# A change to a kernel

A Trainium2 kernel in raw Bass. Each change is traced through the code before it is run; then its result is given, and at the end why.

## The inputs

From the reference program:

~~~python
kernel_name = 'mk_hybrid_d1_jaxref_r8_04bc92'
~~~

The reference program's inputs, by name, type and shape:

~~~text
L0_attn_a_x: float32 [4, 1024, 128]
L0_attn_a_W_q: float32 [128, 64]
L0_attn_a_W_k: float32 [128, 64]
L0_attn_a_W_v: float32 [128, 64]
L0_attn_a_W_o: float32 [64, 128]
L0_attn_b_time_decay: float32 [128]
L0_attn_b_time_mix_k: float32 [128]
L0_attn_b_time_mix_v: float32 [128]
L0_attn_b_time_mix_r: float32 [128]
L0_attn_b_Wk: float32 [128, 128]
L0_attn_b_Wv: float32 [128, 128]
L0_attn_b_Wr: float32 [128, 128]
L0_attn_b_Wo: float32 [128, 128]
L0_ffn_router_W: float32 [128, 8]
L0_ffn_router_b: float32 [8]
L0_ffn_W1: float32 [8, 128, 512]
L0_ffn_b1: float32 [8, 512]
L0_ffn_W2: float32 [8, 512, 128]
L0_ffn_b2: float32 [8, 128]
~~~

## The kernel

This version passes the check below. Parts that the changes do not touch are left out, as marked.

~~~python
from contextlib import ExitStack
import concourse.bass as bass
from concourse import mybir
ALU = mybir.AluOpType
ACT = mybir.ActivationFunctionType
F32 = mybir.dt.float32
BF16 = mybir.dt.bfloat16
I32 = mybir.dt.int32
AX_X = mybir.AxisListType.X
P = 128
GT = 4
EPS = 1e-5
ROUND = 16582912.0
NB = 3
ND = 16
NW = 8
RW = 132
RSTD = P
MEAN = P + 1
GATE = P + 2
IDC = P + 3
NOWHERE = 65536
# ... lines 23 to 29 stand in the diff
    if n > 0:
        eng.wait_ge(sem, n)
def batch_of(batches, g):
    return next(b for b, groups in enumerate(batches) if g in groups)
def batch_ending(batches, g):
    return next((b for b, groups in enumerate(batches) if groups[-1] == g), None)
def hybrid_block(nc, x, w_q, w_k, w_v, w_o, time_decay, mix_v, mix_r, rw_v, rw_r, rw_o,
                 router_w, router_b, w1b, w2, b2, out):
    B, T, D = x.shape
    H = w_q.shape[1]
    E, _, W1C = w1b.shape
    DF = w2.shape[1]
    assert D == P and 2 * H == P
    TOK = B * T
    NT = TOK // P
    NG = NT // GT
    assert T // P // GT == 2
    assert NORM_BATCHES[-1][-1] == ROUTE_BATCHES[-1][-1] == NG - 1
    C = DF // P
    ST = NT + E - 1
    GW = GT * P
    YC = P + 1 + E
    VC = H + E
    KC = VC + H
    LASTB = len(ROUTE_BATCHES) - 1
    LASTG = NG - 1
    for b, slots in STAGES[:-1]:
        before_it = sum(n for last, n in STAGES if last < b)
        assert (before_it + slots - 1) * P < (ROUTE_BATCHES[b][-1] + 1) * GW - E * (P - 1)
    assert sum(slots for _, slots in STAGES) == ST and STAGES[-1][0] == LASTB
    CAP = TOK + P
    CAPT = CAP // P
    SPARE = E - 1
# ... lines 63 to 70 left out
    with ExitStack() as ctx:
# ... lines 72 to 77 left out
        bank0 = psum("bank0", [P, 512])
# ... lines 79 to 82 left out
        bank = [bank0, pair1[:, 0], pair1[:, 1], bank3, pair4[:, 0], pair4[:, 1], pair6[:, 0], pair6[:, 1]]
        mix_pair = [pair1, pair4]
        ident = sb("ident", [P, P])
        center = sb("center", [P, P])
        causal = sb("causal", [P, P])
        before = sb("before", [P, P], BF16)
# ... lines 89 to 114 left out
        w2s = sb("w2s", [P, E, C, D])
# ... lines 116 to 154 left out
        posb = [sb(f"posb{b}", [P, GT * len(groups) + 1, E]) for b, groups in enumerate(ROUTE_BATCHES)]
# ... lines 156 to 173 left out
        xsn = [sb(f"xsn{b}", [P, D]) for b in range(NB)]
        xsT = [sb(f"xsT{b}", [P, P]) for b in range(NB)]
        w1s = [sb(f"w1s{b}", [P, W1C]) for b in range(NW)]
        hT = [sb(f"hT{b}", [P, C, P]) for b in range(NB)]
# ... lines 178 to 187 left out
        s_w2 = sem("s_w2")
# ... lines 189 to 192 left out
        BOTH = "st1 rs1 xn xT xTe st2 rs2 lead oh pos posb place xnew lgs".split()
        AS = {n: sem(f"a_{n}") for n in BOTH + ("qkp vp rel v phi z zq kvT kv scores am upd state o oe y "
                                                "dmax rden lold lnew").split()}
# ... lines 196 to 208 left out
        s_w1 = [sem(f"s_w1_{b}") for b in range(NW)]
        s_sct = [sem(f"s_sct{b}") for b in range(ND)]
        s_xsn = sem("s_xsn")
        s_xsT = sem("s_xsT")
        s_xsTe = sem("s_xsTe")
        s_hA = sem("s_hA")
        s_hD = sem("s_hD")
# ... lines 216 to 219 left out
        s_ys = sem("s_ys")
        def stage_of_batch(b):
            return next(s for s, (last, _) in enumerate(STAGES) if b <= last)
        def stage_slots(s):
            first = sum(n for _, n in STAGES[:s])
            return range(first, first + STAGES[s][1])
        def stage_of_slot(i):
            return next(s for s in range(len(STAGES)) if i in stage_slots(s))
        def rows_of_stage(s):
            return GT * sum(len(groups) for b, groups in enumerate(ROUTE_BATCHES) if stage_of_batch(b) == s)
# ... lines 230 to 252 left out
        def _(sp):
# ... lines 254 to 261 left out
            for l in range(2):
# ... lines 263 to 272 left out
                if l == 0:
# ... lines 274 to 277 left out
                    sp.dma_start(b2b[:].rearrange("p e d -> p (e d)"),
                                 b2.rearrange("e d -> (e d)").rearrange("(o n) -> o n", o=1).to_broadcast([P, E * D])
                                 ).then_inc(s_w2, 16)
                    for e in range(E):
                        sp.dma_start(w2s[:, e], w2[e].rearrange("(c f) d -> f c d", c=C)).then_inc(s_w2, 16)
# ... lines 283 to 301 left out
        def _(pool):
            nc.gpsimd.memset(neg_half[:], -0.5)
            nc.gpsimd.memset(ident[:], 0.0)
# ... lines 305 to 307 left out
            nc.gpsimd.affine_select(out=ident[:], in_=ident[:], compare_op=ALU.not_equal, fill=1.0, base=0,
# ... lines 309 to 311 left out
            def late_constants():
# ... lines 313 to 330 left out
                for s, (_, slots) in enumerate(STAGES):
                    first = stage_slots(s)[0]
                    nc.gpsimd.iota(slot_i[:, first:first + slots], pattern=[[1, slots]], base=0,
# ... lines 334 to 351 left out
            def row_scales(S, b):
                groups = ROUTE_BATCHES[b]
# ... lines 354 to 360 left out
                p = g % 2
                pool.wait_ge(AS["z"], g + 1)
                pool.wait_ge(AS["phi"], g + 1)
                after(pool, AS["y"], g - 1)
                nc.gpsimd.tensor_tensor(op[p][0:H, :], zT[p][:], qk[p][0:H, :], ALU.mult).then_inc(AS["zq"], 1)
            def old_logits(g):
                pool.wait_ge(AS["kv"], g + 1)
                pool.wait_ge(AS["rs1"], 3 * (batch_of(NORM_BATCHES, g) + 1))
                nc.gpsimd.tensor_tensor(lold[:, tiles(g)], kv[g % 2][:, :, H:VC], per_tile(std1[:, tiles(g)], GT),
                                        ALU.mult).then_inc(AS["lold"], 1)
            def rows_ready(l, S, g):
                b = batch_of(ROUTE_BATCHES, g)
                pool.wait_ge(S["xnew"], g + 1)
                pool.wait_ge(S["rs2"], 2 * (b + 1))
                pool.wait_ge(s_gate[l], 2 * (b + 1))
                pool.wait_ge(S["place"], b + 1)
            def send_tile(l, t):
                b = batch_of(ROUTE_BATCHES, t // GT)
                pool.indirect_dma_start(sorted_rows[l], bass.IndirectOffsetOnAxis(ap=place[:, t:t + 1], axis=0),
                                        rows[:, t, :], None).then_inc(s_sent[l][stage_of_batch(b)], 16)
            def send(l, S, g, half=None):
                if half != 1:
                    rows_ready(l, S, g)
                for t in range(g * GT + (GT // 2 if half == 1 else 0), (g + 1) * GT - (GT // 2 if half == 0 else 0)):
                    send_tile(l, t)
            def scatter(l, i):
                b = i % ND
                pool.wait_ge(s_ys, l * ST + i + 1)
                pool.indirect_dma_start(x_new[l], bass.IndirectOffsetOnAxis(ap=xs[b][:, IDC:IDC + 1].bitcast(I32),
                                                                            axis=0),
                                        ys[b][:], None, bounds_check=TOK - 1, oob_is_err=False
                                        ).then_inc(s_sct[b], 16)
# ... lines 393 to 399 stand in the diff
                pool.indirect_dma_start(x_new[0], bass.IndirectOffsetOnAxis(ap=pad[:, IDC:IDC + 1].bitcast(I32), axis=0),
                                        pad[:, 0:P], None, bounds_check=TOK - 1, oob_is_err=False
                                        ).then_inc(s_sent[0][0], 16)
            scales(AS, 0)
            late_constants()
            for b in range(1, len(NORM_BATCHES) - 1):
                scales(AS, b)
            first_indirect()
            for k in range(NG + 1):
                if k == 2:
                    scales(AS, len(NORM_BATCHES) - 1)
                if (b := batch_ending(ROUTE_BATCHES, k - 3)) is not None:
                    row_scales(AS, b)
                if 0 <= k - 1 < NG:
                    z_dot_q(k - 1)
                if k - 4 >= 0:
                    send(0, AS, k - 4, 0)
                if 0 <= k - 1 < NG:
                    old_logits(k - 1)
                if k - 4 >= 0:
                    send(0, AS, k - 4, 1)
            send(0, AS, 5)
            row_scales(AS, LASTB)
            experts(0)
            for b in range(3):
                scales(BS, b)
            for k in range(NG + 1):
                if k == 1:
                    scales(BS, 3)
                    scales(BS, 4)
                if (b := batch_ending(ROUTE_BATCHES, k - 2)) is not None:
                    row_scales(BS, b)
                if k - 3 >= 0:
                    send(1, BS, k - 3)
            row_scales(BS, LASTB)
            experts(1)
        @block.scalar
        def _(act):
# ... lines 438 to 457 left out
            def evac_xT(S, g, read):
                act.wait_ge(S["xT"], g + 1)
                after(act, S[read], g - 1)
                nc.scalar.copy(xnT[g % 2][:], bank[0][:]).then_inc(S["xTe"], 1)
            def lexp(l, S, b):
                t = span(ROUTE_BATCHES[b])
# ... lines 464 to 468 left out
                nc.scalar.activation(ex[:], bank[1][:], ACT.Exp)
                nc.scalar.activation(rl[:], bank[1][:], ACT.Relu).then_inc(AS["rel"], 1)
            def evac_v(g):
                act.wait_ge(AS["vp"], g + 1)
                after(act, AS["kvT"], g - 1)
                nc.scalar.copy(vT[g % 2][:], bank[2][0:VC, :]).then_inc(AS["v"], 1)
            def evac_kv(g):
                act.wait_ge(AS["kvT"], g + 1)
                after(act, AS["o"], g - 1)
                after(act, AS["lold"], g - 1)
                nc.scalar.copy(kv[g % 2][:, :, VC:KC], bank[1][:, 0:GT * H].rearrange("p (j c) -> p j c", j=GT))
                nc.scalar.copy(kv[g % 2][:, :, 0:VC], bank[3][:, 0:GT * VC].rearrange("p (j c) -> p j c", j=GT)
                               ).then_inc(AS["kv"], 1)
            def evac_o(g):
                act.wait_ge(AS["o"], g + 1)
                after(act, AS["y"], g - 1)
                nc.scalar.copy(op[g % 2][H:P, :], bank[5][H:P, :]).then_inc(AS["oe"], 1)
            def output_weights():
                act.wait_ge(s_wc_pe, 2)
                nc.scalar.copy(woT[:], bank[3][:, 0:H]).then_inc(s_wc_act, 1)
                act.wait_ge(s_wc_pe, 3)
                nc.scalar.copy(wox[H:P, D + 1:YC], bank[3][H:P, H:H + E]).then_inc(s_wc_act, 1)
            def load_w1(l, i):
                after(act, s_rA, l * ST + i - NW + 1)
                after(act, s_rD, l * ST + i - NW + 1)
                act.wait_ge(s_etab[l], 2 * (stage_of_slot(i) + 1))
                e = act.value_load(etab[0:1, i:i + 1], min_val=0, max_val=E - 1)
                act.dma_start(w1s[i % NW][:], w1b[bass.ds(e, 1)].rearrange("o d f -> (o d) f")
                              ).then_inc(s_w1[i % NW], 16)
            def attn_slot(k):
                if k < NG:
                    phi_parts(k)
# ... lines 501 to 508 stand in the diff
                    norm(AS, k + 2)
                if k < NG:
                    evac_v(k)
                if 0 <= k - 1 < NG:
                    evac_o(k - 1)
# ... lines 514 to 521 stand in the diff
                src = mix_pair[g % 2][:].rearrange("t b (j w d) -> t b j w d", j=2, w=2)
                for i in range(2):
                    last = nc.scalar.activation(sg[:, 2 * i:2 * i + 2], src[:, i, :, 1], ACT.Tanh, scale=0.5)
                last.then_inc(BS["sig"], 1)
            def evac_x2T(g):
                act.wait_ge(BS["x2T"], g + 1)
                after(act, BS["logits"], g - 1)
                nc.scalar.copy(x2T[g % 2][:], bank[3][:]).then_inc(BS["x2Te"], 1)
            def mix_slot(k):
                if k + 1 < NG:
                    evac_xT(BS, k + 1, "mix")
                if 0 <= k - 1 < NG:
                    gates_of_mix(k - 1)
                if k + 2 < NG:
# ... lines 536 to 555 stand in the diff
                    for c in range(on_act(i)):
                        last = nc.scalar.activation(hT[i % NB][:, c], bank[2 + i % 2][:, c * P:(c + 1) * P], ACT.Relu,
# ... lines 558 to 567 stand in the diff
                    if i + 1 < ST:
# ... lines 569 to 576 stand in the diff
            nc.scalar.copy(wc[:], bank[1][:, 0:3 * H + E]).then_inc(s_wc_act, 1)
            evac_xT(AS, 0, "vp")
            norm(AS, 1)
            for k in range(NG + 1):
                attn_slot(k)
                if k == 0:
                    output_weights()
                if k == 1:
                    act.wait_ge(s_wmix, 16 * 6)
                    nc.scalar.activation(edec[:], vec[:, 0:1], ACT.Exp).then_inc(s_decay, 1)
                    act.wait_ge(s_decay, 1)
                    nc.scalar.activation(decay[:], edec[:], ACT.Exp, scale=-1.0).then_inc(s_decay, 1)
            experts(0)
            norm(BS, 0)
            evac_xT(BS, 0, "mix")
            norm(BS, 1)
            for k in range(NG + 1):
                mix_slot(k)
            experts(1)
        @block.vector
        def _(dve):
            def moments(S, w, g):
                done = S[("st1", "st2")[w - 1]]
                stats = (stats1, stats2)[w - 1]
                for t in range(g * GT, (g + 1) * GT):
                    last = nc.vector.bn_stats(stats[:, t], val(t))
                last.then_inc(done, 1)
                dve.wait_ge(done, 2 * g + 1)
                for t in range(g * GT, (g + 1) * GT):
                    to = mv1[:, t] if w == 1 else rows[:, t, MEAN:MEAN + 2]
                    last = nc.vector.bn_aggr(to, stats[:, t])
                last.then_inc(done, 1)
            def first_moments(l, g):
                dve.wait_ge(s_x_in[g], 16 * (l + 1))
                moments((AS, BS)[l], 1, g)
            def choose(l, S, b, half=None):
                t = span(ROUTE_BATCHES[b])
                n = GT * len(ROUTE_BATCHES[b])
# ... lines 615 to 618 left out
                    ins.then_inc(s_route[l], 1)
                    dve.wait_ge(s_route[l], done[0])
                rev = rev8[:].unsqueeze(1).to_broadcast([P, n, E])
                if half != 1:
                    logits_of(l, S, b, t, n, step)
                if half != 0:
                    argmax_of(S, b, t, n, rev, step)
            def logits_of(l, S, b, t, n, step):
                dve.wait_ge(S["rs2"], 2 * (b + 1))
                if l == 0:
                    dve.wait_ge(AS["lold"], ROUTE_BATCHES[b][-1] + 1)
                    step(nc.vector.tensor_tensor(lsum[:, t], lnew[:, t], lold[:, t], ALU.add))
                    sums = lsum[:, t]
                elif b == LASTB:
                    dve.wait_ge(S["lnew"], 1)
                    sums = lnew[:, t]
                else:
                    dve.wait_ge(S["logits"], ROUTE_BATCHES[b][-1] + 1)
                    sums = bank[6][:, 0:n * E].rearrange("p (j e) -> p j e", e=E)
                nc.vector.tensor_tensor(ls[:, t], sums, per_tile(column(RSTD, t), n), ALU.mult
                                        ).then_inc(S["lgs"], 1)
                dve.wait_ge(S["lgs"], b + 1)
                step(nc.vector.tensor_tensor(lg[:, t], ls[:, t], rtb[:].unsqueeze(1).to_broadcast([P, n, E]),
                                             ALU.add))
                step(nc.vector.tensor_reduce(mx[:, t], lg[:, t], AX_X, ALU.max))
            def argmax_of(S, b, t, n, rev, step):
                nc.vector.tensor_tensor(ld[:, t], lg[:, t], per_tile(mx[:, t], n), ALU.subtract
                                        ).then_inc(S["lead"], 1)
                dve.wait_ge(S["lead"], b + 1)
                step(nc.vector.scalar_tensor_tensor(out=rv[:, t], in0=ld[:, t], scalar=0.0, in1=rev,
                                                    op0=ALU.is_equal, op1=ALU.mult))
                step(nc.vector.tensor_reduce(top[:, t], rv[:, t], AX_X, ALU.max))
                nc.vector.tensor_tensor(oh[:, t], rev, per_tile(top[:, t], n), ALU.is_equal).then_inc(S["oh"], 1)
# ... lines 652 to 658 stand in the diff
                                        so_far.unsqueeze(1).to_broadcast([P, n + 1, E]), ALU.add
                                        ).then_inc(S["posb"], 1)
                dve.wait_ge(S["posb"], 2 * b + 1)
                nc.vector.tensor_tensor(pick[:, t], posb[b][:, 0:n], oh[:, t], ALU.mult).then_inc(S["posb"], 1)
                dve.wait_ge(s_le[l], b + 1)
                nc.vector.tensor_reduce(sm[:, t], le[:, t], AX_X, ALU.add).then_inc(s_gate[l], 1)
                dve.wait_ge(S["posb"], 2 * b + 2)
                with nc.allow_low_precision(reason="whole numbers below 2**24"):
                    nc.vector.tensor_reduce(place[:, t], pick[:, t], AX_X, ALU.add).then_inc(S["place"], 1)
                dve.wait_ge(s_gate[l], 2 * b + 1)
                nc.vector.reciprocal(column(GATE, t), sm[:, t]).then_inc(s_gate[l], 1)
                if b == LASTB:
                    nc.vector.tensor_copy(ends[:], posb[b][0:1, n]).then_inc(s_ends[l], 1)
            outs = pair6[:, :, 0:2 * YC].rearrange("p b (j c) -> p b j c", c=YC)
            def by_bank(a):
                return a.rearrange("p (b j) -> p b j", b=2)
            def denominators(g):
                t = tiles(g)
                dve.wait_ge(AS["y"], g + 1)
                nc.vector.tensor_scalar(by_bank(dmax[:, t]), outs[:, :, :, D], 1e-6, None, ALU.max
                                        ).then_inc(AS["dmax"], 1)
                dve.wait_ge(AS["dmax"], g + 1)
                nc.vector.reciprocal(rden[:, t], dmax[:, t]).then_inc(AS["rden"], 1)
            def add_attention(g):
                t = tiles(g)
                dve.wait_ge(AS["rden"], g + 1)
                nc.vector.tensor_tensor(lnew[:, t].rearrange("p (b j) e -> p b j e", b=2), outs[:, :, :, D + 1:YC],
                                        by_bank(rden[:, t]).unsqueeze(3).to_broadcast([P, 2, 2, E]), ALU.mult
                                        ).then_inc(AS["lnew"], 1)
                for j in range(GT):
                    v = val(g * GT + j)
                    last = nc.vector.scalar_tensor_tensor(out=v, in0=outs[:, j // 2, j % 2, 0:D],
                                                          scalar=rden[:, g * GT + j:g * GT + j + 1], in1=v,
# ... lines 692 to 721 left out
            def last_attn_slot():
                denominators(LASTG - 1)
                mask_scores(LASTG)
                slot_table(0, 0, (0, 1, 2))
                add_state(LASTG)
                placed(0, AS, LASTB - 2)
                add_attention(LASTG - 1)
                choose(0, AS, LASTB - 1)
            def attn_slot(k):
# ... lines 731 to 736 left out
                if (b := batch_ending(ROUTE_BATCHES, k - 4)) is not None and b < LASTB - 1:
# ... lines 738 to 742 left out
                if (b := batch_ending(ROUTE_BATCHES, k - 3)) is not None and b < LASTB:
                    choose(0, AS, b)
                if 0 <= k - 2 < NG:
                    dve.wait_ge(AS["xnew"], k - 1)
                    moments(AS, 2, k - 2)
# ... lines 748 to 774 left out
            def mix_slot(k):
# ... lines 776 to 779 left out
                if (b := batch_ending(ROUTE_BATCHES, k - 3)) is not None and b < LASTB:
                    placed(1, BS, b)
                if k == NG - 1:
                    slot_table(1, 0, (0, 1, 2))
                if (b := batch_ending(ROUTE_BATCHES, k - 2)) is not None and b < LASTB:
                    choose(1, BS, b)
                if 0 <= k - 1 < LASTG - 1:
                    dve.wait_ge(BS["xnew"], k)
                    moments(BS, 2, k - 1)
# ... lines 789 to 793 left out
            def keep_logits():
                t = span(ROUTE_BATCHES[LASTB])
                dve.wait_ge(BS["logits"], NG)
                nc.vector.tensor_copy(lnew[:, t], bank[6][:, 0:GT * len(ROUTE_BATCHES[LASTB]) * E].rearrange(
# ... lines 798 to 802 left out
            def slot_table(l, s, parts):
                n = [sum(TABLE_STEPS) * s + (0, 2, 5)[s] + sum(TABLE_STEPS[:parts[0]])]
                final = s == len(STAGES) - 1
                b, count = STAGES[s]
                where = stage_slots(s)
                i = slice(where[0], where[0] + count)
# ... lines 809 to 812 left out
                def per_slot(a):
                    return a.unsqueeze(1).to_broadcast([1, count, E])
                if 0 in parts:
                    so_far = posb[b][0:1, GT * len(ROUTE_BATCHES[b])]
# ... lines 817 to 825 left out
                if 1 in parts:
                    nc.vector.tensor_tensor(past[:, i], slot_i[:, i].unsqueeze(2).to_broadcast([1, count, E]),
# ... lines 828 to 839 left out
                if 3 in parts:
                    step(nc.vector.tensor_scalar(cover[:, s, 1:E + 1], cumt[:, s], float(count), None, ALU.min))
# ... lines 842 to 863 left out
                last.then_inc(s_setup_dve, 1)
            def experts(l):
                def norm_rows(i):
                    b = i % ND
                    dve.wait_ge(s_xs[b], dmas(l, i, ND))
                    after(dve, s_xsT, l * ST + i - NB + 1)
                    nc.vector.tensor_scalar(xsn[i % NB][:], xs[b][:, 0:D], xs[b][:, MEAN:MEAN + 1],
                                            xs[b][:, RSTD:RSTD + 1], ALU.subtract, ALU.mult).then_inc(s_xsn, 1)
                def hidden(i):
                    b = i % ND
                    e = dve.value_load(etab[0:1, i:i + 1], min_val=0, max_val=E - 1)
                    dve.wait_ge(s_xsn, l * ST + i + 1)
                    nc.vector.scalar_tensor_tensor(out=xs[b][:, 0:D],
                                                   in0=b2b[:, bass.ds(e, 1), :].rearrange("p o d -> p (o d)"),
                                                   scalar=xs[b][:, GATE:GATE + 1], in1=xs[b][:, 0:D],
                                                   op0=ALU.mult, op1=ALU.add).then_inc(s_pre, 1)
                    dve.wait_ge(s_hD, l * ST + i + 1)
                    after(dve, s_ye, l * ST + i - NB + 1)
                    for c in range(on_act(i), C):
                        f = (c - on_act(i)) * P
                        last = nc.vector.tensor_scalar(hT[i % NB][:, c], bank[4 + i % 2][:, f:f + P],
                                                       w1s[i % NW][:, DF + c:DF + c + 1], 0.0, ALU.add,
                                                       ALU.max)
                    last.then_inc(s_rD, 1)
                def add_y(i):
                    b = i % ND
                    dve.wait_ge(s_ye, l * ST + i + 1)
                    dve.wait_ge(s_pre, l * ST + i + 1)
                    after(dve, s_sct[b], dmas(l, i, ND) - 16)
                    nc.vector.scalar_tensor_tensor(out=ys[b][:], in0=bank[6 + i % 2][:, 0:P],
                                                   scalar=xs[b][:, GATE:GATE + 1], in1=xs[b][:, 0:D],
                                                   op0=ALU.mult, op1=ALU.add).then_inc(s_ys, 1)
# ... lines 896 to 913 stand in the diff
                    if i + 1 < ST:
# ... lines 915 to 931 stand in the diff
            nc.vector.memset(wox[:], 0.0).then_inc(s_zeroed, 1)
            dve.wait_ge(s_zeroed, 1)
            nc.vector.memset(wox[0:H, D:D + 1], 1.0).then_inc(s_zeroed, 1)
            nc.vector.memset(sc[0][:, 0:1], 0.0)
            nc.vector.memset(gone[:], 0.0)
            nc.vector.memset(cover[:], 0.0)
            for g in range(6):
                first_moments(0, g)
            dve.wait_ge(s_const, 2)
            whole_tiles()
            dve.wait_ge(s_rtb, 16)
            for k in range(NG):
                attn_slot(k)
            last_attn_slot()
            experts(0)
            for g in range(3):
                first_moments(1, g)
            dve.wait_ge(s_decay, 2)
            scan_mix(0)
            first_moments(1, 3)
            for k in range(NG + 1):
                mix_slot(k)
            experts(1)
        @block.tensor
        def _(pe):
            def weights():
                pe.wait_ge(s_const, 1)
                pe.wait_ge(s_wattn, 16 * 4)
                nc.tensor.matmul(bank[1][:, 0:3 * H + E], center[:], wraw[:], start=True, stop=True
                                 ).then_inc(s_wc_pe, 1)
            def output_weights():
                pe.wait_ge(s_wo, 16 * 2)
                nc.tensor.transpose(bank[3][:, 0:H], wo_lo[:], ident[0:H, 0:H]).then_inc(s_wc_pe, 1)
# ... lines 965 to 967 left out
            def transpose_x(S, g):
                pe.wait_ge(S["xn"], g + 1)
                after(pe, S["xTe"], g)
                for j in range(GT):
                    last = nc.tensor.transpose(bank[0][:, j * P:(j + 1) * P], xn[g % 2][:, j], ident[:])
                last.then_inc(S["xT"], 1)
            def count(S, b, to):
                t = span(ROUTE_BATCHES[b])
                n = GT * len(ROUTE_BATCHES[b])
                pe.wait_ge(S["oh"], b + 1)
                after(pe, S["posb"], 2 * b - 1)
                nc.tensor.matmul(to[:, 0:n * E], before[:], oh[:, t].rearrange("p j e -> p (j e)"), start=True,
                                 stop=False, skip_group_check=True)
                for j in range(n):
                    o = oh[:, t.start + j:t.start + j + 1].to_broadcast([P, n - j, E])
                    last = nc.tensor.matmul(to[:, E * (j + 1):E * (n + 1)].rearrange("p (i e) -> p i e", e=E),
                                            ones_bf[:], o, start=False, stop=(j == n - 1), skip_group_check=True)
                last.then_inc(S["pos"], 1)
# ... lines 986 to 993 left out
            def project_v(g):
                after(pe, AS["v"], g)
                counted = [b for b, groups in enumerate(ROUTE_BATCHES) if groups[-1] + 4 <= g]
                after(pe, AS["posb"], 2 * len(counted) - 1)
# ... lines 998 to 1008 left out
            def turn_kv(g):
# ... lines 1010 to 1014 left out
                for j in range(GT):
                    t = slice(j * P, (j + 1) * P)
                    nc.tensor.transpose(bank[1][:, j * H:(j + 1) * H], qk[p][H:P, t], ident[H:P, H:P])
                for j in range(GT):
                    t = slice(j * P, (j + 1) * P)
                    last = nc.tensor.transpose(bank[3][:, j * VC:(j + 1) * VC], vT[p][:, t], ident[0:VC, 0:VC])
# ... lines 1021 to 1027 left out
                    last = nc.tensor.matmul(bank[5][0:H, H * j:H * n].rearrange("v (i k) -> v i k", k=H),
                                            kv[p][:, j, 0:H], kv[p][:, j:j + 1, VC:KC].to_broadcast([P, n - j, H]),
                                            start=(j == 0), stop=(j == n - 1))
                last.then_inc(AS["upd"], 1)
            def read_intra(g):
                p = g % 2
                pe.wait_ge(AS["am"], g + 1)
                after(pe, AS["oe"], g)
                for j in range(GT):
                    t = slice(j * P, (j + 1) * P)
                    nc.tensor.matmul(bank[5][H:P, t], kv[p][:, j, VC:KC], am[:, j], start=(j == 0), stop=False,
                                     skip_group_check=True)
            def read_inter(g):
                p = g % 2
                pe.wait_ge(AS["state"], g + 1)
                for j in range(GT):
                    if p == 0 and j == 0:
                        continue
                    t = slice(j * P, (j + 1) * P)
                    before_t = state[p][:, j - 1] if j > 0 else state[0][:, GT - 1]
                    last = nc.tensor.matmul(bank[5][H:P, t], before_t, qk[p][0:H, t], start=False,
                                            stop=(j == GT - 1), skip_group_check=True)
                last.then_inc(AS["o"], 1)
            def project_out(g):
                p = g % 2
                pe.wait_ge(AS["oe"], g + 1)
                pe.wait_ge(AS["zq"], g + 1)
                after(pe, AS["xnew"], g)
                after(pe, AS["lnew"], g)
                if g == 0:
                    pe.wait_ge(s_setup_dve, 3)
                    pe.wait_ge(s_wc_act, 3)
                for j in range(GT):
# ... lines 1061 to 1066 stand in the diff
                if (b := batch_ending(ROUTE_BATCHES, k - 4)) is not None and b < LASTB - 1:
                    pe.wait_ge(AS["v"], k)
                    count(AS, b, bank[2])
                if 0 <= k - 2 < NG:
                    project_out(k - 2)
                if 0 <= k - 1 < NG:
                    score(k - 1)
                    turn_kv(k - 1)
                if k + 1 < NG:
                    transpose_x(AS, k + 1)
                if 0 <= k - 1 < NG:
                    updates(k - 1)
                    read_intra(k - 1)
                if k < NG:
                    project_v(k)
# ... lines 1082 to 1089 stand in the diff
                pe.wait_ge(BS["xTe"], g + 1)
                after(pe, BS["vm"], g - 1)
                for j in range(GT):
                    t = slice(j * P, (j + 1) * P)
                    o = mix_pair[p][:, j // 2, 2 * P * (j % 2):2 * P * (j % 2 + 1)]
                    nc.tensor.matmul(o, xnT[p][:, t], wx[:].rearrange("p w d -> p (w d)"), start=True, stop=False)
                    last = nc.tensor.matmul(o, sc[p][:, t], wp[:].rearrange("p w d -> p (w d)"), start=False,
                                            stop=True)
                last.then_inc(BS["mix"], 1)
            def transpose_x2(g):
                pe.wait_ge(BS["xnew"], g + 1)
                after(pe, BS["x2Te"], g)
                for j in range(GT):
                    last = nc.tensor.transpose(bank[3][:, j * P:(j + 1) * P], val(g * GT + j), ident[:])
                last.then_inc(BS["x2T"], 1)
            def logits(g):
                b = batch_of(ROUTE_BATCHES, g)
                first = (g - ROUTE_BATCHES[b][0]) * GT
                pe.wait_ge(BS["x2Te"], g + 1)
                after(pe, BS["lgs"], b)
                for j in range(GT):
                    last = nc.tensor.matmul(bank[6][:, E * (first + j):E * (first + j + 1)],
                                            x2T[g % 2][:, j * P:(j + 1) * P], wc[:, 3 * H:3 * H + E],
                                            start=True, stop=True)
                last.then_inc(BS["logits"], 1)
            def mix_slot(k):
                if k + 1 < NG:
                    transpose_x(BS, k + 1)
                if k == NG:
                    logits(k - 2)
                if (b := batch_ending(ROUTE_BATCHES, k - 3)) is not None and b < LASTB:
                    count(BS, b, bank[7])
                if 0 <= k - 2 < LASTG - 1:
                    logits(k - 2)
                if k < NG:
                    mix(k)
                if 0 <= k - 1 < LASTG:
                    transpose_x2(k - 1)
            def setup_transposes():
                pe.wait_ge(s_wmix, 16 * 6)
                nc.tensor.transpose(bank[7][:, 0:P], rwo[:], ident[:])
                nc.tensor.transpose(bank[7][:, P:2 * P], rwr[:], ident[:]).then_inc(s_setup_pe, 1)
            def setup_product():
                pe.wait_ge(s_setup_dve, 1)
                nc.tensor.matmul(bank[6][:, 0:P], rwv[:], rwoT[:], start=True, stop=True).then_inc(s_setup_pe, 1)
            def experts(l):
# ... lines 1136 to 1143 stand in the diff
                    for half, ready, used in ((0, s_hA, s_rA), (1, s_hD, s_rD)):
                        after(pe, used, l * ST + i - 1)
                        first_c, n = ((0, on_act(i)), (on_act(i), C - on_act(i)))[half]
                        for c in range(n):
                            f = (first_c + c) * P
                            mm = nc.tensor.matmul(bank[2 + 2 * half + i % 2][:, c * P:(c + 1) * P],
                                                  w1s[i % NW][:, f:f + P], xsT[i % NB][:], start=True, stop=True)
                        mm.then_inc(ready, 1)
                def second(i):
                    pe.wait_ge(s_etab[l], 2 * stage_of_slot(i) + 1)
                    e = pe.value_load(etab[0:1, i:i + 1], min_val=0, max_val=E - 1)
# ... lines 1155 to 1194 stand in the diff
            pe.wait_ge(s_zeroed, 2)
            for k in range(NG + 1):
                attn_slot(k)
                if k == 0:
                    output_weights()
                    setup_transposes()
                if k == 1:
                    setup_product()
            experts(0)
            keep_clock(8)
            pe.wait_ge(s_x_in[0], 32)
            keep_clock(2)
            pe.wait_ge(BS["rs1"], 1)
            keep_clock(2)
            transpose_x(BS, 0)
            for k in range(NG + 1):
                mix_slot(k)
            keep_clock(2)
            experts(1)
_INS = ['L0_attn_a_x', 'L0_attn_a_W_q', 'L0_attn_a_W_k', 'L0_attn_a_W_v', 'L0_attn_a_W_o',
        'L0_attn_b_time_decay', 'L0_attn_b_time_mix_v', 'L0_attn_b_time_mix_r',
        'L0_attn_b_Wv', 'L0_attn_b_Wr', 'L0_attn_b_Wo',
        'L0_ffn_router_W', 'L0_ffn_router_b', 'L0_ffn_W1_b1', 'L0_ffn_W2', 'L0_ffn_b2']
def kernel(**inputs):
    import numpy as _np
    import concourse.bacc as _bacc
    from concourse import mybir as _mybir
    from concourse.bass_utils import run_bass_kernel_spmd as _run
    nc = _bacc.Bacc("TRN2", target_bir_lowering=False, num_devices=1)
    arrays, args = {}, []
    w1, b1 = _np.asarray(inputs['L0_ffn_W1']), _np.asarray(inputs['L0_ffn_b1'])
    by_chunk = b1.reshape(b1.shape[0], -1, P).transpose(0, 2, 1)
    inputs = dict(inputs, L0_ffn_W1_b1=_np.concatenate([w1, by_chunk], axis=2))
# ... lines 1228 to 1235 left out
~~~

## The check

Each version is built for the chip and then run in the instruction-level simulator with its race detector on. The run must end, and the outputs must be finite and agree with the reference within bounds. A version can fail by a data race, a semaphore race, a deadlock, NaN or inf, wrong values, a read of memory that it has not written, or a refusal by the build. The simulator fills memory that was never written with NaN and refuses most reads of bytes that still belong to an earlier tile.

## Change 1, to the kernel above

~~~diff
--- before.py
+++ after.py
@@ -23,7 +23,7 @@
 NORM_BATCHES = [[0], [1], [2, 3], [4, 5], [6, 7]]
 ROUTE_BATCHES = [[0], [1], [2], [3], [4], [5], [6, 7]]
 STAGES = [(3, 9), (5, 8), (6, 22)]
-CHOOSE_AT, COUNT_AT, TABLE_AT = 2, 4, 5
+CHOOSE_AT, COUNT_AT, PLACE_AT, TABLE_AT = 2, 4, 4, 5
 TABLE_STEPS = (3, 1, 2)
 WIDE = 13
 def after(eng, sem, n):
@@ -393,7 +393,7 @@
             def experts(l):
                 for i in range(ST):
                     scatter(l, i)
-                    if i == COUNT_AT - 1:
+                    if i == PLACE_AT:
                         for g in ROUTE_BATCHES[LASTB]:
                             send(l, (AS, BS)[l], g)
             def first_indirect():
@@ -501,8 +501,7 @@
                 if 0 <= k - 1 < NG:
                     evac_kv(k - 1)
                 if k == NG:
-                    for i in range(NW // 4):
-                        load_w1(0, i)
+                    load_w1(0, 0)
                 if k + 1 < NG:
                     evac_xT(AS, k + 1, "vp")
                 if k + 2 < NG:
@@ -514,8 +513,7 @@
                 if (b := batch_ending(ROUTE_BATCHES, k - 3)) is not None and b < LASTB:
                     lexp(0, AS, b)
                 if k == NG:
-                    for i in range(NW // 4, NW // 2):
-                        load_w1(0, i)
+                    load_w1(0, 1)
             def gates_of_mix(g):
                 act.wait_ge(BS["mix"], g + 1)
                 after(act, BS["vm"], g)
@@ -536,20 +534,18 @@
                     norm(BS, k + 2)
                 if k == NG:
                     lexp(1, BS, LASTB - 1)
-                    for i in range(NW // 4):
-                        load_w1(1, i)
+                    load_w1(1, 0)
                 if 0 <= k - 1 < NG:
                     evac_x2T(k - 1)
                 if (b := batch_ending(ROUTE_BATCHES, k - 2)) is not None and b < LASTB - 1:
                     lexp(1, BS, b)
                 if k == NG:
-                    for i in range(NW // 4, NW // 2):
-                        load_w1(1, i)
+                    load_w1(1, 1)
             def experts(l):
                 def evac_xs(i):
                     act.wait_ge(s_xsT, l * ST + i + 1)
                     after(act, s_hD, l * ST + i - NB + 1)
-                    nc.scalar.copy(xsT[i % NB][:], bank[i % 2][:, 0:P]).then_inc(s_xsTe, 1)
+                    nc.scalar.copy(xsT[i % NB][:], bank[0][:, 0:P]).then_inc(s_xsTe, 1)
                 def relu(i):
                     act.wait_ge(s_hA, l * ST + i + 1)
                     after(act, s_ye, l * ST + i - NB + 1)
@@ -558,10 +554,10 @@
                                                     bias=w1s[i % NW][:, DF + c:DF + c + 1])
                     last.then_inc(s_rA, 1)
                 evac_xs(0)
+                load_w1(l, 2)
+                relu(0)
+                load_w1(l, 3)
                 evac_xs(1)
-                relu(0)
-                for i in range(NW // 2, NW - 2):
-                    load_w1(l, i)
                 for i in range(ST):
                     if i + 2 < ST:
                         evac_xs(i + 2)
@@ -569,8 +565,8 @@
                         relu(i + 1)
                     if i == CHOOSE_AT + 1:
                         lexp(l, (AS, BS)[l], LASTB)
-                    if i - 2 + NW < ST:
-                        load_w1(l, i - 2 + NW)
+                    for j in ((4, 5), (6,), (7,))[i] if i < 3 else range(i + 5, min(i + 6, ST)):
+                        load_w1(l, j)
             fetch_table(ACT.Exp)
             norm(AS, 0)
             act.wait_ge(s_wc_pe, 1)
@@ -652,7 +648,7 @@
             def placed(l, S, b):
                 t = span(ROUTE_BATCHES[b])
                 n = GT * len(ROUTE_BATCHES[b])
-                counts = bank[6][:, P:] if b == LASTB else (bank[2], bank[7])[l]
+                counts = bank[1] if b == LASTB else (bank[2], bank[7])[l]
                 dve.wait_ge(S["pos"], b + 1)
                 so_far = cap8[:] if b == 0 else posb[b - 1][:, GT * len(ROUTE_BATCHES[b - 1])]
                 nc.vector.tensor_tensor(posb[b][:], counts[:, 0:(n + 1) * E].rearrange("p (j e) -> p j e", e=E),
@@ -896,18 +892,18 @@
                 S = (AS, BS)[l]
                 final = len(STAGES) - 1
                 dve.wait_ge(s_w2, 16 * (1 + E))
-                for i in range(3):
-                    norm_rows(i)
+                norm_rows(0)
                 if l == 0:
                     placed(0, AS, LASTB - 1)
                     denominators(LASTG)
                     add_attention(LASTG)
                 else:
                     keep_logits()
+                norm_rows(1)
                 hidden(0)
                 dve.wait_ge(S["xnew"], NG)
-                for g in ROUTE_BATCHES[LASTB]:
-                    moments(S, 2, g)
+                moments(S, 2, LASTG - 1)
+                norm_rows(2)
                 for i in range(ST):
                     if i + 3 < ST:
                         norm_rows(i + 3)
@@ -915,17 +911,17 @@
                         hidden(i + 1)
                     add_y(i)
                     if i == 0:
+                        moments(S, 2, LASTG)
                         slot_table(l, 0, (3,))
-                        slot_table(l, 1, (0,))
                     if i == 1:
-                        slot_table(l, 1, (1, 2))
-                    if i == TABLE_AT - 1:
+                        slot_table(l, 1, (0, 1, 2))
+                    if i == TABLE_AT - 2:
                         slot_table(l, 1, (3,))
                     if i == CHOOSE_AT:
                         choose(l, S, LASTB, 0)
                     if i == CHOOSE_AT + 1:
                         choose(l, S, LASTB, 1)
-                    if i == COUNT_AT - 1:
+                    if i == PLACE_AT:
                         placed(l, S, LASTB)
                     if TABLE_AT <= i < TABLE_AT + 3:
                         slot_table(l, final, (i - TABLE_AT,))
@@ -1061,6 +1057,9 @@
                     last = nc.tensor.matmul(bank[6 + j // 2][:, YC * (j % 2):YC * (j % 2 + 1)],
                                             op[p][:, j * P:(j + 1) * P], wox[:], start=True, stop=True)
                 last.then_inc(AS["y"], 1)
+            def keep_clock(n):
+                for _ in range(n):
+                    nc.tensor.matmul(bank[0][:], ident[:], w2s[:, 0].rearrange("f c d -> f (c d)"), start=True, stop=True)
             def attn_slot(k):
                 if k < NG:
                     project_qk(k)
@@ -1082,8 +1081,10 @@
                 if 0 <= k - 1 < NG:
                     read_inter(k - 1)
                 if k == NG:
+                    pe.wait_ge(s_w2, 16 * (1 + E))
+                    keep_clock(2)
+                    count(AS, LASTB - 1, bank[2])
                     project_out(LASTG)
-                    count(AS, LASTB - 1, bank[2])
             def mix(g):
                 p = g % 2
                 pe.wait_ge(BS["scan"], g + 1)
@@ -1136,8 +1137,8 @@
                 S = (AS, BS)[l]
                 def turn(i):
                     pe.wait_ge(s_xsn, l * ST + i + 1)
-                    after(pe, s_xsTe, l * ST + i - 1)
-                    nc.tensor.transpose(bank[i % 2][:, 0:P], xsn[i % NB][:], ident[:]).then_inc(s_xsT, 1)
+                    after(pe, s_xsTe, l * ST + i)
+                    nc.tensor.transpose(bank[0][:, 0:P], xsn[i % NB][:], ident[:]).then_inc(s_xsT, 1)
                 def first(i):
                     pe.wait_ge(s_xsTe, l * ST + i + 1)
                     pe.wait_ge(s_w1[i % NW], dmas(l, i, NW))
@@ -1155,40 +1156,32 @@
                     pe.wait_ge(s_rA, l * ST + i + 1)
                     pe.wait_ge(s_rD, l * ST + i + 1)
                     after(pe, s_ys, l * ST + i - 1)
-                    if i == COUNT_AT:
-                        pe.wait_ge(S["posb"], 2 * LASTB + 1)
                     for c in range(C):
                         mm = nc.tensor.matmul(bank[6 + i % 2][:, 0:P], hT[i % NB][:, c],
                                               w2s[:, bass.ds(e, 1), c, :].rearrange("p o d -> p (o d)"),
                                               start=(c == 0), stop=(c == C - 1))
                     mm.then_inc(s_ye, 1)
-                pe.wait_ge(s_w2, 16 * (1 + E))
-                assert COUNT_AT % 2 == 0
                 if l == 1:
                     transpose_x2(LASTG)
                 turn(0)
-                turn(1)
                 if l == 1:
                     logits(LASTG)
                 pe.wait_ge(S["posb"], 2 * (LASTB - 1) + 1)
                 first(0)
+                turn(1)
                 if l == 0:
                     pe.wait_ge(AS["xnew"], NG)
                     pe.wait_ge(AS["lnew"], NG)
                 else:
                     pe.wait_ge(BS["lnew"], 1)
                 for i in range(ST):
-                    if i == COUNT_AT:
-                        after(pe, s_ys, l * ST + i - 1)
-                        count(S, LASTB, bank[6][:, P:])
+                    if i + 1 < ST:
+                        first(i + 1)
                     if i + 2 < ST:
                         turn(i + 2)
-                    if i + 1 < ST:
-                        first(i + 1)
+                    if i == COUNT_AT:
+                        count(S, LASTB, bank[1])
                     second(i)
-            def keep_clock(n):
-                for _ in range(n):
-                    nc.tensor.matmul(bank[0][:], ident[:], w2s[:, 0].rearrange("f c d -> f (c d)"), start=True, stop=True)
             weights()
             transpose_x(AS, 0)
             pe.wait_ge(s_const, 2)
~~~

### Trace

1. Hunks in order.
- a: adds PLACE_AT = 4.
- b: Pool sends the last route batch after scatter(4), not scatter(3).
- c to f: `load_w1` 0 and 1 written out; NW // 4 = 2 and NW // 2 = 4, so loads 0,1 | 2,3 become 0 | 1, in both layers.
- g: `evac_xs` reads bank[0] only.
- h: Act prologue becomes evac_xs(0), load 2, relu(0), load 3, evac_xs(1).
- i: Act loop loads (4,5), 6, 7, then i+5.
- j: `placed` for LASTB reads bank[1].
- k: DVE prologue spreads norm_rows 0, 1, 2; moments(LASTG) moves to i = 0.
- l: slot_table(l,1,...) parts move; placed(LASTB) moves to i = 4.
- m: `keep_clock` defined earlier; writes bank[0], reads w2s[:, 0].
- n: at k == NG, PE waits s_w2, runs keep_clock(2), then count before project_out(LASTG).
- o: `turn` writes bank[0], waits s_xsTe ≥ l*ST+i.
- p: PE experts drops the posb and s_w2 waits, moves turn(1), swaps first and turn, counts into bank[1] at i = 4.

2. Constants. ST = 9+8+22 = 39, LASTB = 6, STAGES[-1][0] = 6 and NG-1 = 7, so NG = 8, NT = 32, E = 8. Stage slots are 0-8, 9-16, 17-38.

3. Weight loads. Loaded: 0, 1, 2, 3, then 4, 5 (i=0), 6, 7, 8 at i=3, up to 38 at i=33; from i=34 the range is empty. All 39 are loaded once. Load j reuses w1s[j % 8] after s_rA, s_rD ≥ j-7. Load 8 at i=3 needs 1. Load 38 at i=33 needs 31; relu(34) is already issued. `act.wait_ge(s_etab[l], 2 * (stage_of_slot(i) + 1))`: load 9 comes at i=4 and needs s_etab ≥ 4. Load 17 comes at i=12 and needs 6. Which table parts raise s_etab is in lines left out. All stage-1 parts are done by DVE i=3, and the final parts run at i=5 to 7. DVE i=3 needs hidden(4) and add_y(3), hence relu(3) and first(4), which need Act only through i=2. No cycle.

4. bank[0] in experts. turn(i) waits s_xsTe ≥ l*ST+i, meaning evac_xs(i-1) has finished reading. evac_xs(i) waits s_xsT ≥ l*ST+i+1. The two strictly alternate, which suffices for one bank. For l=1, turn(0) waits 39, the last evac of layer 0. xsT[i % 3] reuse is still guarded by s_hD ≥ i-2.

5. New keep_clock(2) at k == NG. The last Act read of bank[0] is evac_xT(AS, 7) at k=6, which raises xTe to 8. Does PE know of it? `evac_xT(S, g, read)` with read "vp" guards xnT by project_v, so project_qk(7) or project_v(7) reads xnT at k=7. The waits of `project_qk` are left out. A printed chain also exists. read_inter(7) comes just before, `turn_kv` precedes it, and project_out(6) at k=8 waits `AS["oe"]` ≥ 7. evac_o(6) is issued on Act at k=7, after evac_xT(7) at k=6. The Trainium skill page "PSUM — Partial Sum Buffer" states that the ScalarE queue is strict FIFO, and PE's wait sits on the later instruction's completion. w2s is covered by `pe.wait_ge(s_w2, 16 * (1 + E))`, now earlier, which also covers second(). The output is C*D columns into 512, the same instruction moved. turn(0) follows on PE; the same page states matmuls complete in program order. Closed.

6. Prologue deadlock, layer 0. PE: count(AS,5), project_out(7), turn(0), posb ≥ 11, first(0), turn(1). DVE: norm_rows(0), placed(5), denominators(7), add_attention(7), norm_rows(1), hidden(0). count(5) needs oh ≥ 6 from choose(5) in last_attn_slot, which does not need y for group 7. placed(5) needs s_le ≥ 6; Act's lexp(5) runs at k=8, after evac_o(7). Act: evac_xs(0), relu(0) needs first(0), which needs xsTe ≥ 1, load 0 and posb 11. All are available. evac_xs(1) needs turn(1), which needs norm_rows(1), issued before hidden(0). Loads 2 and 3 need s_etab ≥ 2, as loads 0 and 1 did. No cycle.

7. Prologue, layer 1. PE: transpose_x2(7), turn(0), logits(7), first(0), turn(1). DVE: norm_rows(0), keep_logits (needs logits ≥ 8), norm_rows(1). logits(7) no longer follows turn(1), so norm_rows(1) after keep_logits is consistent. evac_x2T(7) runs at Act k=8, before evac_xs(0). Last readers of bank[0]: evac_xT(BS,7), waited by `pe.wait_ge(BS["xTe"], g + 1)` in mix(7).

8. Loop cycle check. PE i: first(i+1), turn(i+2), second(i). Act i: evac(i+2), relu(i+1). DVE i: norm(i+3), hidden(i+1), add_y(i). PE 0: first(1) needs evac(1), load 1, rA ≥ 0. turn(2) needs norm_rows(2), which follows hidden(0) and moments(6). second(0) needs relu(0) and hidden(0). norm(i+3) waits s_xsT ≥ i+1, long met. second(i) needs relu(i), from Act i-1, which needed turn(i+1) from PE i-1. Fine through i=38.

9. count into bank[1] at PE i=4. It waits oh ≥ 7, raised by choose half 1 at DVE i=3 after add_y(3), which needs second(3), issued earlier. Earlier readers of bank[1]: in layer 0, evac_kv(7), completed before Act's evac_xs copies that PE waited on. In layer 1, bank[1] is pair1[:, 0], used by mix for even g, read by gates_of_mix(6) on Act and a DVE step (left out), both ahead of relu and hidden instructions that PE has waited on. Columns: n = 8, first matmul 0:64 with start, later ones up to 72. Columns 64:72 have their bits cleared by the start and are overwritten by j=0. placed reads 72 columns after pos ≥ 7. The next writer of bank[1] is mix(0) in layer 1, after PE waited on s_ys values raised after placed; bank[1] is no longer used by turn. The dropped posb wait protected bank[6], which count no longer touches.

10. placed(LASTB) at DVE i=4. It needs count (PE i=4, needing only first(5), turn(6)) and s_le ≥ 7. lexp runs at Act i=3 and follows lead from DVE i=3. Act i=3 blocks there while DVE i=3 needs second(3), needing relu(3), already issued. DVE i=4 hidden(5) needs first(5), needing evac(5) from Act i=3, issued before lexp. add_y(4) needs relu(4), also before lexp. Closed. The final slot_table part 0 at i=5 reads posb[6]; placed itself waits posb ≥ 14 after that write.

11. moments order. moments(6) waits 13, moments(7) waits 15; the counts stay in order. moments(7) comes after `dve.wait_ge(S["xnew"], NG)`. row_scales(LASTB) on Pool precedes scatter(0) and needs st2 = 16. DVE i=0 reaches it after add_y(0), with no need of a scatter, since ND = 16. choose at i=2 gets rs2. norm_rows(3) needs only stage-0 rows, sent for groups 0 to 3 earlier.

12. Pool send at i=4. scatter(4) needs add_y(4), then place ≥ 7 from DVE i=4. Stage-2 loads (slot 17) are first needed by norm_rows(17) at DVE i=14. No cycle.

13. slot_table moves. Stage 1 parts 0 to 2 run together with n = 6+2+0; stage 0 already calls (0,1,2) together. Order on DVE stays (0,3), (1,0-2), (1,3), final, so step counts keep their sequence. Part 0 reads posb[5], written in the prologue. The bodies are partly left out.

14. No cycle or unguarded access appears in the printed lines. The riskiest new accesses are the single-bank turn, closed by `after(pe, s_xsTe, l * ST + i)`, and keep_clock's write to bank[0], ordered through the wait on `AS["oe"]`. The forecast is a pass.

Verdict before the run: it passes the check (chance of passing: 77 in 100).

### Result

The version passed the check.

## Why change 1 passed

A near version failed with a data race:

~~~text
PsumBankConflict: PSUM bank conflict (core 0): Activation READ(bank0) and the earlier PE WRITE(bank0) both use PSUM bank 0, partitions 0-31, and nothing orders them: the earlier instruction is PE instruction #358 and engine Activation is only synchronized with PE instructions through #345.
Prior Instruction I-8485 :  PE Matmult out=[dt.float32@bank0_set+192:[[512, 128], [1, 8]]] in=[dt.bfloat16@oh_set+248:[[256, 128], [1, 8]], dt.bfloat16@ones_bf_set:[[128, 128], [1, 128]]] start_tensor_calc=False stop_tensor_calc=True tile_size=(128, 128) tile_position=(0, 0)  update:S[a_pos]++1
[cut]
~~~

From that version to this one:

~~~diff
--- before.py
+++ after.py
@@ -546,5 +546,5 @@
                     act.wait_ge(s_xsT, l * ST + i + 1)
                     after(act, s_hD, l * ST + i - NB + 1)
-                    nc.scalar.copy(xsT[i % NB][:], bank[i % 2][:, 0:P]).then_inc(s_xsTe, 1)
+                    nc.scalar.copy(xsT[i % NB][:], bank[0][:, 0:P]).then_inc(s_xsTe, 1)
                 def relu(i):
                     act.wait_ge(s_hA, l * ST + i + 1)
@@ -649,5 +649,5 @@
                 t = span(ROUTE_BATCHES[b])
                 n = GT * len(ROUTE_BATCHES[b])
-                counts = bank[COUNT_AT % 2][:, P:] if b == LASTB else (bank[2], bank[7])[l]
+                counts = bank[1] if b == LASTB else (bank[2], bank[7])[l]
                 dve.wait_ge(S["pos"], b + 1)
                 so_far = cap8[:] if b == 0 else posb[b - 1][:, GT * len(ROUTE_BATCHES[b - 1])]
@@ -1138,6 +1138,6 @@
                 def turn(i):
                     pe.wait_ge(s_xsn, l * ST + i + 1)
-                    after(pe, s_xsTe, l * ST + i - 1)
-                    nc.tensor.transpose(bank[i % 2][:, 0:P], xsn[i % NB][:], ident[:]).then_inc(s_xsT, 1)
+                    after(pe, s_xsTe, l * ST + i)
+                    nc.tensor.transpose(bank[0][:, 0:P], xsn[i % NB][:], ident[:]).then_inc(s_xsT, 1)
                 def first(i):
                     pe.wait_ge(s_xsTe, l * ST + i + 1)
@@ -1176,10 +1176,10 @@
                     pe.wait_ge(BS["lnew"], 1)
                 for i in range(ST):
+                    if i + 1 < ST:
+                        first(i + 1)
                     if i + 2 < ST:
                         turn(i + 2)
-                    if i + 1 < ST:
-                        first(i + 1)
                     if i == COUNT_AT:
-                        count(S, LASTB, bank[i % 2][:, P:])
+                        count(S, LASTB, bank[1])
                     second(i)
             weights()
~~~

The tightest place is the PSUM bank for `count(S, LASTB, ...)` at i = 4. The Trainium skill page "PSUM — Partial Sum Buffer" gives the rule: two engines on one bank and quadrant collide even at disjoint columns.

The near version put the count in `bank[i % 2][:, P:]`, bank 0, which `turn(6)` had just written. The message names the last count matmul. Its offset 192 is P + E*8 (j = 7), its `oh` offset 248 is tile 31, and it updates `a_pos`.

The message is cut before it names the Activation read. The printed waits leave only `evac_xs(6)`: earlier copies from bank 0 finish before `turn(6)`, and later copies from bank 0 wait on a `turn` issued after the count. Its latest wait on PE is `s_xsT` ≥ 7 from `turn(6)`; its other wait, `s_hD` ≥ 4, comes from the earlier `first(3)`. The numbers fit: #345, plus 4 matmuls of `first(5)` (C = 512/128), plus 9 of the count, is #358. No wait ordered that copy against the count.

Here `turn` and `evac_xs` use `bank[0]` alone. They alternate through `after(pe, s_xsTe, l * ST + i)` and the `s_xsT` wait. That leaves `bank[1]` free in the expert loop for `count(S, LASTB, bank[1])`. Its only reader there is `placed`, behind `dve.wait_ge(S["pos"], b + 1)`. This version was not run on a chip.

The trace in hindsight. Steps 4 and 9 decided it: `turn` is confined to bank 0, so bank 1 is free for the count.

Two steps are false:
- Step 10, "needing only first(5), turn(6)": count also waits `oh` ≥ 7 and `posb` ≥ 11.
- Step 13, "written in the prologue": true for layer 0 only; in layer 1 `placed(1, BS, 5)` runs in `mix_slot` at k = 8.

Steps 3, 10, 11, 12 and 13 rested on left-out lines: the `s_etab` increments, the waits of `lexp` and `row_scales`, `dmas`, the slot loads and the table bodies. Step 9 did so for the DVE reader of `pair1`. The pass settles these doubts for the simulator only.

To carry over. When a matmul output is moved into spare columns of a PSUM bank, list every other engine's access to that bank around the write and check that a wait orders each one. Disjoint columns in the same bank and quadrant do not separate them.
